# A change to a kernel

A Trainium2 kernel in Tile for eight cores. Each change is traced through the code before it is run; then its result is given, and at the end why.

## The inputs

From the reference program:

~~~python
kernel_name = 'mk_audio_tower_d1_tok_audfeat512_r4_ba0586'
~~~

The reference program's inputs, by name, type and shape, before any split over the cores:

~~~text
x: bfloat16 [16, 8008, 1]
L0_tok_W: bfloat16 [128, 64]
L0_tok_pos_embed: bfloat16 [1, 250, 128]
L0_attn_A: bfloat16 [2, 128, 16]
L0_attn_D_skip: bfloat16 [2, 128]
L0_attn_WB: bfloat16 [2, 128, 16]
L0_attn_bB: bfloat16 [2, 16]
L0_attn_WC: bfloat16 [2, 128, 16]
L0_attn_bC: bfloat16 [2, 16]
L0_attn_Wdt: bfloat16 [2, 128, 128]
L0_attn_bdt: bfloat16 [2, 128]
L0_attn_Wlin: bfloat16 [2, 128, 128]
L0_attn_blin: bfloat16 [2, 128]
L0_attn_Wdec: bfloat16 [128, 128]
L0_attn_bdec: bfloat16 [128]
L0_ffn_Wr: bfloat16 [128, 8]
L0_ffn_br: bfloat16 [8]
L0_ffn_W1: bfloat16 [8, 128, 512]
L0_ffn_b1: bfloat16 [8, 512]
L0_ffn_W2: bfloat16 [8, 512, 128]
L0_ffn_b2: bfloat16 [8, 128]
~~~

## The kernel

This version passes the check below. Parts that the changes do not touch are left out, as marked.

~~~python
from concourse import mybir, bass
from concourse.masks import make_identity
from concourse.mybir import AluOpType as ALU, ActivationFunctionType as ACT
BF = mybir.dt.bfloat16
HF = mybir.dt.float16
F32 = mybir.dt.float32
L = 249
P = 125
LP = 2 * P
D, N, E, FF = 128, 16, 8, 512
NG = 16
XL = 8008
def input_shard_spec():
    return {"x": (("core_a", "core_b", "hbm"), None, None)}
class Plan:
# ... lines 16 to 22 stand in the diff
            self.readers.setdefault(k, []).append(t["n"])
        for k in w:
            t["deps"].update(self.readers.pop(k, ()))
            if k in self.writer:
# ... lines 27 to 85 stand in the diff
    out = outs[0]
    V, S, G, T = nc.vector, nc.scalar, nc.gpsimd, nc.tensor
    x, pos = ins["x"], ins["L0_tok_pos_embed"]
    def dram(t, offset, ap):
        a = t[tuple(slice(None) for _ in t.shape)]
        return bass.AP(a.tensor, offset, ap)
    with tc.sbuf_pool(name="const", bufs=1) as cp, tc.sbuf_pool(name="work", bufs=1) as wp, \
            tc.psum_pool(name="ps", bufs=1) as pp, tc.tile_pool(name="dr", bufs=1, space=bass.MemoryType.DRAM) as dp:
        def ct(shape, dt, name):
            return cp.tile(shape, dt, name=name)
        bufs_of = {"W": 4, "O": 1, "G": 1, "H": 1, "X": 1}
        def bank(shape, tag, name):
            return pp.tile(shape, F32, name=name, tag=tag, bufs=bufs_of[tag])
        S.preload_act_table_set("natural_log_exp_and_others")
# ... lines 100 to 102 left out
        ident = ct([128, 128], BF, "ident")
        make_identity(nc, ident[:])
        wdt = ct([D, 2, D], BF, "wdt")
        wlin = ct([D, 2, D], BF, "wlin")
        wb = ct([D, 2, N], BF, "wb")
        wc = ct([D, 2, N], BF, "wc")
        at = ct([D, 2, N], BF, "at")
        wdec = ct([D, D], BF, "wdec")
        vb = ct([2, 128], BF, "vb")
        vr = ct([8, 128], BF, "vr")
        w1 = ct([D, E, FF], BF, "w1")
        w1z = ct([D, E, FF], BF, "w1z")
        w1p = ct([D, E, FF], HF, "w1p")
        w2 = ct([128, E, 4, D], BF, "w2")
        b2r = ct([E, D], BF, "b2r")
        wr = ct([D, E], BF, "wr")
        wrz = ct([D, E], BF, "wrz")
        wrp = ct([D, E], HF, "wrp")
        bdr = ct([1, D], BF, "bdr")
        Q = nc.sync
# ... lines 123 to 127 left out
        Q.dma_start(out=xr[:, 0, :, :], in_=dram(x, 0, [[32, P], [32 * P, 2], [1, 64]]))
        Q.dma_start(out=post[:], in_=pos[0, :, :].rearrange("(q p) d -> p q d", q=2))
        Q.dma_start(out=wtok[:], in_=ins["L0_tok_W"][:, :])
        Q.dma_start(out=vb[:], in_=ins["L0_attn_bdt"][:, :])
        Q.dma_start(out=at[:], in_=ins["L0_attn_A"].rearrange("i k e -> k i e"))
        Q.dma_start(out=wdt[:], in_=ins["L0_attn_Wdt"].rearrange("i k e -> k i e"))
        Q.dma_start(out=xr[:P - 1, 1, :, :], in_=dram(x, XL, [[32, P - 1], [32 * P, 2], [1, 64]]))
        Q.dma_start(out=wb[:], in_=ins["L0_attn_WB"].rearrange("i k e -> k i e"))
        Q.dma_start(out=xr[P - 1:P, 1, 0, :], in_=dram(x, XL + 32 * (P - 1), [[32, 1], [1, 64]]))
        Q.dma_start(out=wc[:], in_=ins["L0_attn_WC"].rearrange("i k e -> k i e"))
        Q.dma_start(out=vr[4:6, :].rearrange("p (j n) -> p j n", n=N), in_=dram(ins["L0_attn_bB"], 0, [[N, 2], [0, 8], [1, N]]))
        Q.dma_start(out=vr[6:8, :].rearrange("p (j n) -> p j n", n=N), in_=dram(ins["L0_attn_bC"], 0, [[N, 2], [0, 8], [1, N]]))
        Q.dma_start(out=vr[0:2, :], in_=ins["L0_attn_D_skip"][:, :])
        Q.dma_start(out=vr[2:4, :], in_=ins["L0_attn_blin"][:, :])
        def load_up(e):
            W = ins["L0_ffn_W1"]
            Q.dma_start(out=w1[1:, e:e + 2, :], in_=dram(W, e * D * FF + FF, [[FF, D - 1], [D * FF, 2], [1, FF]]))
            Q.dma_start(out=w1z[1:, e:e + 2, :], in_=dram(W, e * D * FF, [[0, D - 1], [D * FF, 2], [1, FF]]))
# ... lines 146 to 162 stand in the diff
        z = ct([128, 248], BF, "z")
        G.memset(z[:], 0.0)
        G.memset(z[:, 120:128], 1.0)
        G.affine_select(out=z[:, 120:128], in_=z[:, 120:128], compare_op=ALU.is_ge, fill=0.0, base=0,
                        pattern=[[-16, 8]], channel_multiplier=1)
        G.affine_select(out=z[:, 120:128], in_=z[:, 120:128], compare_op=ALU.is_ge, fill=0.0, base=15,
                        pattern=[[16, 8]], channel_multiplier=-1)
        NA = 4
        a_t = [ct([128, 4, L], F32, f"a{k}") for k in range(NA)]
        a_l = [ct([128, 8, P], F32, f"al{k}") for k in range(4)]
        for a in a_t + a_l:
            G.memset(a[:, :, 0:1], 0.0)
        yb = [[ct([128, LP], HF, f"yb{i}{b}") for b in range(2)] for i in range(2)]
        rb = [[ct([128, LP], HF, f"rb{i}{b}") for b in range(2)] for i in range(2)]
        xn2 = [ct([P, 2, D], HF, f"xn2{b}") for b in range(2)]
        for i in range(2):
            G.memset(xn2[i][:, :, 0:1], 1.0)
            for b in range(2):
                G.memset(rb[i][b][:, L:], 0.0)
        sela = ct([128, 2, 128, N], BF, "sela")
        wbrep = ct([D, 2, 8, N], BF, "wbrep")
        wcrep = ct([D, 2, 8, N], BF, "wcrep")
        cols = ct([128, 8], F32, "cols")
        bdt = ct([128, 2], F32, "bdt")
        nbdt = ct([128, 2], F32, "nbdt")
        dgd = ct([128, 2, 128], BF, "dgd")
        wf = ct([D, D], HF, "wf")
        brow = ct([1, D], HF, "brow")
        blb = ct([128, 1], BF, "blb")
        wlt = ct([D, D], BF, "wlt")
        wt = ct([64, D], BF, "wt")
        xt = ct([64, 2, 2, P], BF, "xt")
# ... lines 195 to 204 stand in the diff
            return 0.065 + 0.00104 * n
        def vcost(n):
            return 0.07 + 0.00052 * n
        def acost(n, ptr=0):
            return 0.052 + 0.000833 * n + 0.093 * ptr
        def gcost(n):
            return 0.01 + 0.00217 * n
        def psum(key, tag, shape, name):
            R[key] = bank(shape, tag, name)
            return R[key]
        def matmul_px(b):
            px = psum(("px", b), "W", [64, 2, P], "px")
            for q in range(2):
                mm(px[:, q, :], xr[:, b, q, :], ident[:P, :P], q == 0, q == 1)
        def matmul_pw():
            T.matmul(psum("pw", "G", [64, D], "pw")[:], lhsT=wtok[:], rhs=ident[:], start=True, stop=True)
        def tok(h, b, close):
            for q in range(2):
                mm(h[:, q, :], xt[:, b, q, :], wt[:], q == 0, False)
            mm(h.rearrange("p q d -> p (q d)"), ident[:P, :P], post[:].rearrange("p q d -> p (q d)"), False, close)
# ... lines 225 to 247 left out
        def s0_part(k):
            V.tensor_copy(s0[:, 64 * k:64 * k + 64], ident[:, 64 * k:64 * k + 64].unsqueeze(2).to_broadcast([128, 64, N]))
        def sel(i, g):
            V.tensor_tensor(sela[:, i, g * 8:g * 8 + 32], s0[:, g * 8:g * 8 + 32], at[:, i].unsqueeze(1).to_broadcast([128, 32, N]), ALU.mult)
        add("T", 0.12, -10, matmul_pw, w=["pw"], alloc=[("G", "pw")], after=11.4)
        add("S", 0.16, -10, lambda: S.copy(wt[:], R["pw"][:]), r=["pw"], w=["wt"], uses=["pw"])
        for b in range(2):
            k = ("px", b)
            add("T", 0.21, -10 + 3 * b, lambda b=b: matmul_px(b), w=[k], alloc=[("W", k)], after=(11.0, 13.5)[b])
            add("V", 0.33, -10 + 3 * b, lambda b=b: V.tensor_copy(xt[:, b], R["px", b][:]), r=[k], w=[("xt", b)], uses=[k])
            def h1(b=b):
                tok(psum(("h1", b), "HX"[b], [P, 2, D], "h1")[:], b, True)
            add("T", 0.55, -10 + 3 * b, h1, r=[("xt", b), "wt"], w=[("h1", b)], alloc=[("HX"[b], ("h1", b))])
            ln_tasks(f"t{b}", lambda b=b: R["h1", b], (0, 1), xn[b], 0, -9 + 3 * b, ("h1", b), ("h1", b), ("xn", b))
            def py(b=b):
                p = psum(("py", b), "W", [128, 512], "py")
                for q in range(2):
                    mm(p[:, q * P:q * P + P], xn[b][:, q, :], ident[:P, :P], q == 0, q == 1)
            add("T", 0.42, -9 + 3 * b, py, r=[("xn", b)], w=[("py", b)], alloc=[("W", ("py", b))])
            add("S", 0.26, -9 + 3 * b, lambda b=b: S.copy(yb[0][b][:], R["py", b][:, :LP]), r=[("py", b)], w=[("y", 0, b)], uses=[("py", b)])
        for k in range(2):
# ... lines 269 to 277 stand in the diff
        def f():
            V.tensor_copy(bdt[:], R["pvb"][:])
            V.tensor_scalar(nbdt[:], bdt[:], -1.0, 30.0, ALU.mult, ALU.add)
        add("V", 0.26, -9.2, f, r=["pvb"], w=["bdt"], uses=["pvb"])
        def f():
            T.matmul(psum("pv", "O", [128, 8], "pv")[:], lhsT=vr[:], rhs=ident[:8, :8], start=True, stop=True)
        add("T", 0.11, -8, f, w=["pv"], alloc=[("O", "pv")], after=16.3)
        add("V", 0.08, -8, lambda: V.tensor_copy(cols[:], R["pv"][:]), r=["pv"], w=["cols"], uses=["pv"])
        for k, (wsrc, wdst) in enumerate(((wb, wbrep), (wc, wcrep))):
            add("G", 0.34, -9, lambda a=wsrc, c=wdst: G.tensor_copy(c[:], a[:].unsqueeze(2).to_broadcast([D, 2, 8, N])), w=[("wrep", k)], after=14.0 + 0.6 * k)
        for i in range(2):
            add("G", 0.58, (-7, 5)[i], lambda i=i: G.tensor_scalar(dgd[:, i, :], ident[:], cols[:, i:i + 1], None, ALU.mult), r=["cols"], w=[("dgd", i)])
            for g in range(0, 16, 4):
                add("V", 0.34, (-8 if g == 0 else -3) if i == 0 else 3 + g / 4, lambda i=i, g=g: sel(i, g), r=[("s0", g // 8)], w=[("sela", i, g // 4)], after=13.3)
# ... lines 292 to 333 stand in the diff
                    T.matmul(psum(kk, "W", [128, 512], "pbc")[:, :L], lhsT=wrep[:, i].rearrange("k j n -> k (j n)"), rhs=yv, start=True, stop=True)
# ... lines 335 to 388 stand in the diff
                        pu = psum(uk, "W", [128, 512], "pu")
# ... lines 390 to 402 stand in the diff
                    if h == 0:
# ... lines 404 to 414 stand in the diff
                        R["ht", s] = wide("ht", 4, ng, n)
# ... lines 416 to 423 stand in the diff
                    if x == 0:
                        R["hc", s] = wide("hc", 4, ng, n)
                    {"G": G, "V": V}[eng].tensor_tensor(R["hc", s][:, k:k1, c0:], R["ht", s][:, k:k1, c0:], cb[:, lo:hi].unsqueeze(1).to_broadcast([128, k1 - k, hi - lo]), ALU.mult)
                m = (k1 - k) * (hi - lo)
                dep = [("ht", s, k * parts // ng)] + ([("ht", s, 1)] if k1 > ng // 2 and parts == 2 else [])
                add(eng, gcost(m) if eng == "G" else vcost(m), s, f, r=dep + [("bc", 1, i, b)] + ([("hc", s, 0)] if x else []) * 0, w=[("hc", s, x)], uses=[("htr", s)] + ([("hcr", s)] if x else []), alloc=[("hc", ("hcr", s))] if x == 0 else [])
            for x, (eng, k, k1) in enumerate(cuts):
                def f(k=k, k1=k1, x=x):
                    if s % 4 == 0 and x == 0:
                        psum(("po", i, b), "O", [128, 512], "po")
                        mm(R["po", i, b][:, :L], dgd[:, i, :], yv, True, False)
                    po = R["po", i, b]
                    for c in range(k, k1):
# ... lines 437 to 444 stand in the diff
        def jt(j, shape, name, dt=F32):
            return wp.tile(shape, dt, name=f"{name}_{j[0]}{j[1]}")
        def head_pre(b, pr):
            def f():
                h2 = psum(("h2", b), "HX"[b], [P, 2, D], "h2")
                tok(h2[:], b, False)
                mm(h2[:], ones[:, :P], brow[:].unsqueeze(1).to_broadcast([1, 2, D]), False, False)
            add("T", 0.65, pr, f, r=[("xt", b), "wt", "wf"], w=[("h2", b, 0), ("h2", b, 1)], alloc=[("HX"[b], ("h2", b))])
        def job(j, hp, mp, last):
            b, q0, n = j
            qs = range(q0, q0 + n)
            hk = ("h2", b)
            hq = [("h2", b, q) for q in qs]
            nm = f"{b}{q0}"
            jc = WARM
            def h2s():
                return R[hk][:, q0:q0 + n, :]
# ... lines 462 to 468 stand in the diff
                pq = psum(("pq", nm), "G", [128, 512], "pq")
                for k, q in enumerate(qs):
                    mm(pq[:, k * P:k * P + P], xn2[b][:, q, :], ident[:P, :P], k == 0, k == n - 1)
            add("T", 0.1 * n, hp, f, r=[("xn2", nm)], w=[("pq", nm)], alloc=[("G", ("pq", nm))])
            xm = jt(j, [128, n * P], "xm", HF)
            add("S", acost(n * P), hp, lambda: S.copy(xm[:], R["pq", nm][:, :n * P]), r=[("pq", nm)], w=[("xm", nm)], uses=[("pq", nm)])
            rp = hp + 0.3
            def f():
                pr = psum(("pr", nm), "G", [P, n, E], "pr")
                for k in range(n):
# ... lines 479 to 485 stand in the diff
                    V.max(mx[:, k, :], lg[:, k, :])
            add("V", 0.08 * n, rp, f, r=[("lg", nm)], w=[("mx", nm)])
            def f():
                V.tensor_tensor(ex[:], lg[:], mx[:, :, 0:1].to_broadcast([P, n, E]), ALU.subtract)
                V.tensor_tensor(mk[:], lg[:], mx[:, :, 1:2].to_broadcast([P, n, E]), ALU.is_ge)
            add("V", 0.17, rp, f, r=[("lg", nm), ("mx", nm)], w=[("ex", nm), ("mk", nm)])
            add("S", 0.11, rp, lambda: S.activation(ex[:], ex[:], ACT.Exp), r=[("ex", nm)], w=[("ex", nm)])
            add("V", 0.09, rp, lambda: V.reduce_sum(sm[:], ex[:], axis=mybir.AxisListType.X), r=[("ex", nm)], w=[("sm", nm)])
# ... lines 494 to 514 stand in the diff
                    def f(c=c, pk=pk, w1v=w1v):
                        ph = psum(pk, "W", [128, 512], "ph")
# ... lines 517 to 542 stand in the diff
            mine = jt(j, [P, n, D], "mine", BF)
            every = jt(j, [P, 8, n, D], "every", BF)
            add("S", acost(n * D), mp + 0.9, lambda: S.copy(mine[:], h2s()), r=hq + [("h2j", nm)], w=[("mine", nm)], uses=[hk])
            def f():
                with tc.collective(replica_groups=[list(range(8))], shared_outs=[every[:]], sems=1) as cc:
                    (recv,) = cc.sems
                    cc.remote_dma_broadcast_einops(every[:].rearrange("p r q d -> p r (q d)"), mine[:].rearrange("p q d -> p (q d)"), remote_sem=recv, repeat="R p f -> S p R f")
                    cc.wait_inc(recv, 16, acquire=[every[:]])
                ob = out.rearrange("(r b) l d -> b l r d", b=2)[b]
                for k, q in enumerate(qs):
# ... lines 553 to 581 stand in the diff
~~~

## The check

Each version is built for the chip and then run in the instruction-level simulator with its race detector on. The run must end, and the outputs must be finite and agree with the reference within bounds. A version can fail by a data race, a semaphore race, a deadlock, NaN or inf, wrong values, a read of memory that it has not written, or a refusal by the build. The simulator fills memory that was never written with NaN and refuses most reads of bytes that still belong to an earlier tile. Tile gives a tile its slot at its first write; tiles of one tag take their slots in the order in which the code first writes them, while other ready work may be reordered; a deadlock over slots is found when the kernel is built. The race detector takes semaphore waits and drains, with what follows from them, as order. Queue order serves between TensorE's matmuls and transposes, except in the row-tile case below; on another engine it does not order a compute instruction's write after an earlier compute instruction's read, whatever the distance. It also counts as data races, when nothing orders them, two engines on one PSUM bank and 32-partition quadrant, reads included; two matmuls from different row tiles of one tiling mode into one bank and quadrant; and two Pool instructions in which different Q7 cores both read or both write the same 16 partitions, the cores being counted from each operand's start partition. A wait on an engine's compute instruction covers its earlier compute instructions. Most reads of SBUF or PSUM bytes last written under another tensor's name are refused, padding included.

## Change 1, to the kernel above

~~~diff
--- before.py
+++ after.py
@@ -16,7 +16,8 @@
     def __init__(self, rings):
         self.rings, self.tasks, self.writer, self.readers, self.allocs, self.users = rings, [], {}, {}, {t: [] for t in rings}, {}
     def add(self, eng, cost, prio, fn, r=(), w=(), alloc=(), uses=(), lag=0.0, after=0.0):
-        t = dict(eng=eng, cost=cost, prio=prio, fn=fn, deps=set(), lag=lag, after=after, n=len(self.tasks), ring=[])
+        engs = eng if isinstance(eng, dict) else {eng: cost}
+        t = dict(engs=engs, eng=None, any=isinstance(eng, dict), prio=prio, fn=fn, deps=set(), lag=lag, after=after, n=len(self.tasks), ring=list(alloc))
         for k in r:
             if k in self.writer:
                 t["deps"].add(self.writer[k])
@@ -27,59 +28,67 @@
                 t["deps"].add(self.writer[k])
             self.writer[k] = t["n"]
         t["deps"].discard(t["n"])
-        for tag, key in alloc:
-            a = self.allocs[tag]
-            t["ring"].append((tag, key))
-            a.append(key)
+        for _, key in alloc:
             self.users[key] = [t["n"]]
         for key in uses:
             self.users[key].append(t["n"])
         self.tasks.append(t)
     def run(self):
-        free, start, end, order = {}, {}, {}, []
+        tasks, free, start, end = self.tasks, {}, {}, {}
         taken = {tag: [] for tag in self.rings}
-        todo = list(range(len(self.tasks)))
-        def ready(t):
-            at = max(free.get(t["eng"], 0.0), t["after"])
+        todo = list(range(len(tasks)))
+        def gate(u, eng, raw):
+            o = tasks[u]
+            if o["eng"] == eng:
+                return end[u] + (0.0 if eng == "T" or not raw else 0.12) + o["lag"]
+            return end[u] + 0.2 + o["lag"]
+        def ready(t, eng):
+            at = max(free.get(eng, 0.0), t["after"])
             for d in t["deps"]:
                 if d not in end:
                     return None
-                o = self.tasks[d]
-                same = o["eng"] == t["eng"]
-                at = max(at, end[d] + o["lag"] + ((0.0 if t["eng"] == "T" else 0.12) if same else 0.2))
+                at = max(at, gate(d, eng, True))
             for tag, key in t["ring"]:
                 k = len(taken[tag]) - self.rings[tag]
                 if k >= 0:
                     for u in self.users[taken[tag][k]]:
                         if u not in end:
                             return None
-                        at = max(at, end[u] + (0.0 if self.tasks[u]["eng"] == t["eng"] else 0.2))
+                        at = max(at, gate(u, eng, False))
             return at
         while todo:
+            cands = {}
+            for n in todo:
+                t = tasks[n]
+                if any(d not in end for d in t["deps"]):
+                    continue
+                for eng, cost in t["engs"].items():
+                    at = ready(t, eng)
+                    if at is not None:
+                        cands.setdefault(eng, []).append((at, t["prio"], n, cost))
+            assert cands, [tasks[n]["prio"] for n in todo[:20]]
             best = None
-            first = {}
-            for n in todo:
-                t = self.tasks[n]
-                at = ready(t)
-                if at is None:
-                    continue
-                first.setdefault(t["eng"], []).append((at, t["prio"], n))
-            assert first, [self.tasks[n]["prio"] for n in todo[:20]]
-            for eng, c in first.items():
-                lo = min(a for a, _, _ in c)
-                at, prio, n = min((p, a, n) for a, p, n in c if a <= lo + 0.05)[1], 0, min((p, a, n) for a, p, n in c if a <= lo + 0.05)[2]
-                if best is None or at < best[0]:
-                    best = (at, n)
-            at, n = best
-            t = self.tasks[n]
-            start[n], end[n] = at, at + t["cost"]
-            free[t["eng"]] = end[n]
+            for eng, c in cands.items():
+                lo = min(a for a, *_ in c)
+                pick = min((x for x in c if x[0] <= lo + 0.05), key=lambda x: (x[1], x[0], x[2]))
+                for x in sorted(c, key=lambda x: (x[1], x[0], x[2])):
+                    if x[1] >= pick[1] - 0.2:
+                        break
+                    if x[0] < pick[0] + 0.5 * pick[3]:
+                        pick = x
+                        break
+                if best is None or (pick[0], pick[0] + pick[3]) < best[:2]:
+                    best = (pick[0], pick[0] + pick[3], pick[2], eng)
+            at, fin, n, eng = best
+            t = tasks[n]
+            t["eng"], start[n], end[n] = eng, at, fin
+            free[eng] = fin
             for tag, key in t["ring"]:
                 taken[tag].append(key)
-            order.append(n)
             todo.remove(n)
-        for n in sorted(order, key=lambda n: (start[n], n)):
-            self.tasks[n]["fn"]()
+        for n in start:
+            t = tasks[n]
+            t["fn"](t["eng"]) if t["any"] else t["fn"]()
         return start, end
 def kernel(tc, ins, outs):
     nc = tc.nc
@@ -146,17 +155,6 @@
         Q.dma_start(out=w1[0:1, :, :], in_=dram(ins["L0_ffn_b1"], 0, [[E * FF, 1], [1, E * FF]]))
         load_up(0)
         load_up(2)
-        Q.dma_start(out=wlin[:], in_=ins["L0_attn_Wlin"].rearrange("i k e -> k i e"))
-        Q.dma_start(out=wdec[:], in_=ins["L0_attn_Wdec"][:, :])
-        Q.dma_start(out=bdr[:], in_=dram(ins["L0_attn_bdec"], 0, [[D, 1], [1, D]]))
-        load_up(4)
-        load_up(6)
-        Q.dma_start(out=wr[1:, :], in_=ins["L0_ffn_Wr"][1:, :])
-        Q.dma_start(out=wr[0:1, :], in_=dram(ins["L0_ffn_br"], 0, [[E, 1], [1, E]]))
-        Q.dma_start(out=wrz[1:, :], in_=dram(ins["L0_ffn_Wr"], 0, [[0, D - 1], [1, E]]))
-        Q.dma_start(out=b2r[:], in_=ins["L0_ffn_b2"][:, :])
-        for e in range(0, E, 2):
-            Q.dma_start(out=w2[:, e:e + 2, :, :], in_=ins["L0_ffn_W2"][e:e + 2].rearrange("e (p c) d -> p e c d", c=4))
         s0 = ct([128, 128, N], BF, "s0")
         ones = ct([1, 128], BF, "ones")
         G.memset(ones[:], 1.0)
@@ -195,10 +193,10 @@
         EN = mybir.EngineType
         uscr = [[dp.tile([8, NG, L], HF, name=f"uscr{i}{b}") for b in range(2)] for i in range(2)]
         R = {}
-        pl_ = Plan({"W": 4, "O": 1, "G": 1, "H": 1, "X": 1, "at": NA, "al": 4, "pro": 2, "ue4": 8, "bt": 3, "ht": 4, "hc": 4,
-                    "te2": 4, "te1": 4})
+        pl_ = Plan({"W": 4, "O": 1, "G": 1, "H": 1, "X": 1, "ue4": 6, "ue8": 4, "bt": 3, "ht": 4, "hc": 4, "te": 6, "hh": 20})
         add = pl_.add
-        COLD, WARM = 0.000835, 0.00044
+        WARMUP = 384
+        COLD, WARM = 0.000835, 0.000525
         def mm(out_, lhsT, rhs, start, stop):
             T.matmul(out_, lhsT=lhsT, rhs=rhs, start=start, stop=stop, skip_group_check=True)
         def pcost(n):
@@ -269,9 +267,24 @@
             add("V", 0.6, -8.5, lambda k=k: s0_part(k), w=[("s0", k)], after=10.6)
         for k in range(4):
             def zero(k=k):
-                V.memset(w1z[0:1, 2 * k:2 * k + 2, :].rearrange("p e f -> p (e f)"), 0.0)
-            add("V", 0.54, -5 if k < 2 else 0.5, zero, w=[("w1z", k)], after=11)
-        add("V", 0.02, -4, lambda: V.memset(wrz[0:1, :], 0.0), w=["wrz"], after=11)
+                G.memset(w1z[0:1, 2 * k:2 * k + 2, :].rearrange("p e f -> p (e f)"), 0.0)
+            add("G", 1.0, -8, zero, w=[("w1z", k)], after=11)
+        add("G", 0.03, -8, lambda: G.memset(wrz[0:1, :], 0.0), w=["wrz"], after=11)
+        def load(cost, prio, fn, after, key):
+            add("Q", cost, prio, fn, w=[key], lag=2.2, after=after)
+        load(0.45, 0.1, lambda: Q.dma_start(out=wlin[:], in_=ins["L0_attn_Wlin"].rearrange("i k e -> k i e")), 20.5, "wlin")
+        load(0.45, 0.2, lambda: Q.dma_start(out=wdec[:], in_=ins["L0_attn_Wdec"][:, :]), 20.5, "wdec")
+        load(0.45, 0.3, lambda: Q.dma_start(out=bdr[:], in_=dram(ins["L0_attn_bdec"], 0, [[D, 1], [1, D]])), 20.5, "bdr")
+        load(1.6, 2.4, lambda: load_up(4), 20.5, ("w1", 4))
+        load(1.6, 2.5, lambda: load_up(6), 20.5, ("w1", 6))
+        def f():
+            Q.dma_start(out=wr[1:, :], in_=ins["L0_ffn_Wr"][1:, :])
+            Q.dma_start(out=wr[0:1, :], in_=dram(ins["L0_ffn_br"], 0, [[E, 1], [1, E]]))
+            Q.dma_start(out=wrz[1:, :], in_=dram(ins["L0_ffn_Wr"], 0, [[0, D - 1], [1, E]]))
+            Q.dma_start(out=b2r[:], in_=ins["L0_ffn_b2"][:, :])
+        load(1.6, 2.6, f, 20.5, "wr")
+        for e in range(0, E, 2):
+            load(0.8, 2.7, lambda e=e: Q.dma_start(out=w2[:, e:e + 2, :, :], in_=ins["L0_ffn_W2"][e:e + 2].rearrange("e (p c) d -> p e c d", c=4)), 20.5, ("w2", e))
         def f():
             T.matmul(psum("pvb", "O", [128, 2], "pvb")[:], lhsT=vb[:], rhs=ident[:2, :2], start=True, stop=True)
         add("T", 0.11, -9.5, f, w=["pvb"], alloc=[("O", "pvb")], after=12.6)
@@ -292,42 +305,44 @@
         add("V", 0.07, 3, lambda: V.tensor_copy(blb[:], cols[:, 3:4]), r=["cols"], w=["blb"])
         def f():
             T.matmul(psum("pwl", "G", [D, D], "pwl")[:], lhsT=wlin[:, 1, :], rhs=ident[:], start=True, stop=True)
-        add("T", 0.11, 3, f, w=["pwl"], alloc=[("G", "pwl")], after=26)
+        add("T", 0.11, 3, f, r=["wlin"], w=["pwl"], alloc=[("G", "pwl")])
         add("S", 0.16, 3, lambda: S.copy(wlt[:], R["pwl"][:]), r=["pwl"], w=["wlt"], uses=["pwl"])
         def f():
             p = psum("pwf", "H", [D, 2, D], "pwf")
             mm(p[:, 0, :], wlt[:], wdec[:], True, True)
             mm(p[0:1, 1, :], blb[:], wdec[:], False, False)
             mm(p[0:1, 1, :], ones[:, :1], bdr[:], False, True)
-        add("T", 0.33, 3.1, f, r=["wlt", "blb"], w=["pwf"], alloc=[("H", "pwf")])
+        add("T", 0.33, 3.1, f, r=["wlt", "blb", "wdec", "bdr"], w=["pwf"], alloc=[("H", "pwf")])
         def f():
             S.copy(wf[:], R["pwf"][:, 0, :])
             S.copy(brow[:], R["pwf"][0:1, 1, :])
         add("S", 0.32, 3.1, f, r=["pwf"], w=["wf"], uses=["pwf"])
-        add("G", 0.16, 8.5, lambda: G.tensor_tensor(wrp[:], wr[:], wrz[:], ALU.subtract), r=["wrz"], w=["wrp"], after=40)
+        add("G", 0.16, 8.5, lambda: G.tensor_tensor(wrp[:], wr[:], wrz[:], ALU.subtract), r=["wrz", "wr"], w=["wrp"])
         for e in range(E):
-            add("G", 1.11, -6 if e < 4 else 2 * e - 4, lambda e=e: G.tensor_tensor(w1p[:, e, :], w1[:, e, :], w1z[:, e, :], ALU.subtract),
-                r=[("w1z", e // 2)], w=[("w1p", e)], after=19.5 if e < 4 else 30)
+            add("G", 1.11, -6 if e < 4 else e - 1.5, lambda e=e: G.tensor_tensor(w1p[:, e, :], w1[:, e, :], w1z[:, e, :], ALU.subtract),
+                r=[("w1z", e // 2), ("w1", e // 2 * 2)], w=[("w1p", e)], after=18.5 if e < 4 else 26)
         def prologue(i, b, pr):
             y = yb[i][b]
             yk = ("y", i, b)
             if i == 1:
                 def f():
                     T.matmul(psum(("pl", b), "G", [128, 512], "pl")[:, :LP], lhsT=wlin[:, 0, :], rhs=rb[0][b][:], start=True, stop=True)
-                add("T", 0.21, pr, f, r=[("rb", 0, b)], w=[("pl", b)], alloc=[("G", ("pl", b))])
+                add("T", 0.21, pr, f, r=[("rb", 0, b), "wlin"], w=[("pl", b)], alloc=[("G", ("pl", b))])
                 add("S", 0.35, pr, lambda: S.activation(y[:], R["pl", b][:, :LP], ACT.Identity, bias=cols[:, 2:3]), r=[("pl", b), "cols"], w=[yk], uses=[("pl", b)])
             yv = y[:, 0:L]
             k = ("pd", i, b)
             def f():
                 T.matmul(psum(k, "G", [128, 512], "pd")[:, :L], lhsT=wdt[:, i, :], rhs=yv, start=True, stop=True)
             add("T", 0.21, pr, f, r=[yk], w=[k], alloc=[("G", k)])
-            t = {n: wp.tile([128, L], d, name=f"{n}{b}" if d is F32 else f"{n}{i}{b}", tag=f"{n}{b}" if d is F32 else f"{n}{i}{b}") for n, d in (("rr", F32), ("ee", F32), ("ll", F32), ("dt", HF), ("u", HF), ("bb", HF), ("cb", HF))}
+            t = {n: wp.tile([128, L], d, name=f"{n}{i}{b}") for n, d in (("rr", F32), ("ee", F32), ("ll", F32), ("dt", HF), ("u", HF), ("bb", HF), ("cb", HF))}
             R["pro", i, b] = t
             add("S", 0.35, pr, lambda: S.activation(t["rr"][:], R[k][:, :L], ACT.Relu, bias=nbdt[:, i:i + 1], scale=-1.0), r=[k, "bdt"], w=[("rr", i, b)], uses=[k])
             add("S", 0.39, pr, lambda: S.activation(t["ee"][:], t["rr"][:], ACT.Exp, bias=c30[:, 0:1], scale=-1.0), r=[("rr", i, b)], w=[("ee", i, b)])
             add("S", 0.3, pr, lambda: S.activation(t["ll"][:], t["ee"][:], ACT.Ln, bias=1.0), r=[("ee", i, b)], w=[("ll", i, b)])
-            add("V", 0.39, pr, lambda: V.scalar_tensor_tensor(t["dt"][:], R[k][:, :L], bdt[:, i:i + 1], t["ll"][:], ALU.add, ALU.max), r=[k, ("ll", i, b)], w=[("dt", i, b)], uses=[k])
-            add("V", 0.2, pr, lambda: V.tensor_tensor(t["u"][:], t["dt"][:], yv, ALU.mult), r=[("dt", i, b), yk], w=[("u", i, b)])
+            def f():
+                V.scalar_tensor_tensor(t["dt"][:], R[k][:, :L], bdt[:, i:i + 1], t["ll"][:], ALU.add, ALU.max)
+                V.tensor_tensor(t["u"][:], t["dt"][:], yv, ALU.mult)
+            add("V", 0.71, pr, f, r=[k, ("ll", i, b), yk, "bdt"], w=[("dt", i, b), ("u", i, b)], uses=[k])
             for n, (wrep, dst, c) in enumerate(((wbrep, t["bb"], 4), (wcrep, t["cb"], 6))):
                 kk = ("pbc", n, i, b)
                 def f(wrep=wrep, kk=kk):
@@ -335,54 +350,52 @@
                 add("T", 0.21, pr + (0.3, 1)[n], f, r=[yk, ("wrep", n)], w=[kk], alloc=[("W", kk)])
                 add("S", 0.35, pr + (0.3, 1)[n], lambda dst=dst, c=c, kk=kk: S.activation(dst[:], R[kk][:, :L], ACT.Identity, bias=cols[:, c + i:c + i + 1]), r=[kk, "cols"], w=[("bc", n, i, b)], uses=[kk])
             src = uscr[i][b][:]
-            ng = 8 if (i, b) == (1, 1) else 4
-            first = {(0, 0): 3, (0, 1): 1, (1, 0): 1, (1, 1): 0}[i, b]
-            add("Q", 0.05, pr, lambda: Q.dma_start(out=src.rearrange("j g l -> g j l"), in_=t["u"][:]), r=[("u", i, b)], w=[("uscr", i, b)], lag=2.0)
-            for s in range(first, NG // ng):
+            ng = 8 if i else 4
+            add("Q", 0.05, pr, lambda: Q.dma_start(out=src.rearrange("j g l -> g j l"), in_=t["u"][:]), r=[("u", i, b)], w=[("uscr", i, b)], lag=3.3)
+            for s in range(2 if (i, b) == (0, 0) else 0, NG // ng):
                 key = ("ue", i, b, s)
                 tag = f"ue{ng}"
-                def f(s=s, key=key):
-                    R[key] = wp.tile([128, ng, L], HF, name=f"ue{ng}", tag=f"ue{ng}", bufs=(2 if ng == 8 else 8))
+                def f(s=s, key=key, tag=tag):
+                    R[key] = wp.tile([128, ng, L], HF, name=tag, tag=tag, bufs=4 if ng == 8 else 6)
                     Q.dma_start(out=R[key][:].rearrange("p g l -> p (g l)"), in_=bass.AP(src.tensor, src.offset + s * ng * L, [[NG * L, 8], [0, N], [1, ng * L]]))
-                add("Q", 0.45, pr, f, r=[("uscr", i, b)], w=[key], alloc=[("ue4", key)] if ng == 4 else [], lag=2.3 if ng == 4 else 3.2)
+                add("Q", 0.78 * ng / 4, pr, f, r=[("uscr", i, b)], w=[key], alloc=[(tag, key)], lag=2.1)
         def wide(tag, bufs, ng, n):
             return wp.tile([128, 8 * P], HF, name=tag, tag=tag, bufs=bufs)[:, :ng * n].rearrange("p (g c) -> p g c", g=ng)
         def step(s):
-            late = s >= 12
-            i, b, g0 = (s // 8, (s // 4) % 2, (s % 4) * 4) if not late else (1, 1, (s % 2) * 8)
+            late = s >= 8
+            i, b = s // 8, (s // 4) % 2
+            g0 = (s % 2) * 8 if late else (s % 4) * 4
             t = R["pro", i, b]
             dt, u, bb, cb, yv = t["dt"], t["u"], t["bb"], t["cb"], yb[i][b][:, 0:L]
             w = 4 if late else 2
             ng = 2 * w
-            second = s >= 14
+            second = late and s % 4 >= 2
             lo = P if second else 0
             hi = (L if second else P) if late else L
             n = P if late else L
             c0 = 1 if second else 0
             m0 = n - 1
-            a = a_l[s - 12] if late else a_t[s % NA]
-            parts = {0: 2, 13: 2, 15: 2}.get(s, 1)
-            if late:
-                src = {12: None, 13: ("ue", 1, 1, 1), 14: ("ue", 1, 1, 0), 15: ("ue", 1, 1, 1)}[s]
-            else:
-                src = ("ue", i, b, s % 4) if s in (3, 5, 6, 7, 9, 10, 11) else None
-            byd = src is not None
-            if not byd:
-                src = ("ue", "pe", s)
-            ring = [("ue4", src)] if not late else []
+            a = a_l[s % 4] if late else a_t[s % NA]
+            parts = 2 if s in (0, 15) else 1
+            byd = s > 1
+            src = ("ue", i, b, s % 2 if late else s % 4) if byd else ("ue", "pe", s)
+            ring = [] if byd else [("ue4", src)]
+            ab = ("al" if late else "at", s % 4)
+            pec = COLD if s < 2 else WARM
             for h in range(2):
                 k = h * w
                 pk = ("pa", s, h)
                 def f(k=k, pk=pk):
                     pa = psum(pk, "W", [128, 512], "pa")
+                    if 2 <= s < 10:
+                        mm(pa[:, :WARMUP], ident[:], s0[:].rearrange("d c n -> d (c n)")[:, :WARMUP], True, True)
                     for m in range(w):
                         g = g0 + k + m
                         mm(pa[:, m * m0:m * m0 + m0], sela[:, i, g * 8:g * 8 + 8, :].rearrange("d j n -> d (j n)"), dt[:, lo + 1 - c0:hi], m == 0, m == w - 1)
-                add("T", w * m0 * COLD, s - 2.2, f, r=[("dt", i, b)] + [("sela", i, (g0 + k) // 4)], w=[pk], alloc=[("W", pk)])
+                add("T", (w * m0 + (WARMUP if 2 <= s < 10 else 0)) * pec, s - 2.2, f, r=[("dt", i, b)] + [("sela", i, (g0 + k) // 4)], w=[pk], alloc=[("W", pk)])
                 def f(k=k, pk=pk):
                     S.activation(a[:, k:k + w, 1:], R[pk][:, :w * m0].rearrange("p (g l) -> p g l", g=w), ACT.Exp)
-                add("S", acost(w * m0), s - 2.2, f, r=[pk], w=[("a", s, h)], uses=[pk] + ([("at", s)] if h and not late else []),
-                    alloc=[("at", ("at", s))] if h == 0 and not late else [])
+                add("S", acost(w * m0), s - 2.2, f, r=[pk], w=[("a", s, h), ab + (h,)], uses=[pk])
                 if not byd:
                     uk = ("pu", s, h)
                     def f(k=k, uk=uk):
@@ -390,13 +403,12 @@
                         for m in range(w):
                             g = g0 + k + m
                             mm(pu[:, m * n:m * n + n], s0[:, g * 8:g * 8 + 8, :].rearrange("d j n -> d (j n)"), u[:, :n], m == 0, m == w - 1)
-                    add("T", w * n * COLD, s - 2.1, f, r=[("u", i, b), ("s0", (g0 + k) // 8)], w=[uk], alloc=[("W", uk)])
+                    add("T", w * n * pec, s - 2.1, f, r=[("u", i, b), ("s0", (g0 + k) // 8)], w=[uk], alloc=[("W", uk)])
                     def f(k=k, uk=uk, h=h):
                         if h == 0:
-                            tg = "ueL" if late else "ue4"
-                            R[src] = wp.tile([128, ng, n], HF, name=tg, tag=tg, bufs=1 if late else 8)
+                            R[src] = wp.tile([128, ng, n], HF, name="ue4", tag="ue4", bufs=6)
                         S.copy(R[src][:, k:k + w, :], R[uk][:, :w * n].rearrange("p (g l) -> p g l", g=w))
-                    add("S", acost(w * n), s - 2.1, f, r=[uk] + ([("uep", s, 0)] if h else []), w=[("uep", s, h)], uses=[uk] + ([src] if h and not late else []), alloc=ring if h == 0 else [])
+                    add("S", acost(w * n), s - 2.1, f, r=[uk] + ([("uep", s, 0)] if h else []), w=[("uep", s, h)], uses=[uk] + ([src] if h else []), alloc=ring if h == 0 else [])
             q = ng // parts
             for h in range(parts):
                 def f(h=h):
@@ -404,11 +416,11 @@
                         R["bt", s] = wide("bt", 3, ng, n)
                     V.tensor_tensor(R["bt", s][:, h * q:h * q + q, c0:], R[src][:, h * q:h * q + q, lo:hi], bb[:, lo:hi].unsqueeze(1).to_broadcast([128, q, hi - lo]), ALU.mult)
                 dep = [src] if byd else ([("uep", s, h)] if parts == 2 else [("uep", s, 0), ("uep", s, 1)])
-                add("V", vcost(q * (hi - lo)), s - 1.05, f, r=dep + [("bc", 0, i, b)], w=[("bt", s, h)], uses=([src] if not late else []) + ([("btr", s)] if h else []), alloc=[("bt", ("btr", s))] if h == 0 else [])
+                add("V", vcost(q * (hi - lo)), s - 1.05, f, r=dep + [("bc", 0, i, b)], w=[("bt", s, h)], uses=[src] + ([("btr", s)] if h else []), alloc=[("bt", ("btr", s))] if h == 0 else [])
                 if second:
                     def f(h=h):
                         V.tensor_copy(R["bt", s][:, h * q:h * q + q, 0], R["ht", s - 2][:, h * q:h * q + q, P - 1])
-                    add("V", 0.075, s - 0.55, f, r=[("bt", s, h)] + [("ht", s - 2, x) for x in range(2)], w=[("bt", s, h)], uses=[("btr", s), ("htr", s - 2)])
+                    add("V", 0.075, s - 0.55, f, r=[("bt", s, h)] + [("ht", s - 2, 0)], w=[("bt", s, h)], uses=[("btr", s), ("htr", s - 2)])
             for h in range(parts):
                 def f(h=h):
                     if h == 0:
@@ -416,8 +428,8 @@
                     z0, z1 = h * q, h * q + q
                     V.tensor_tensor_scan(R["ht", s][:, z0:z1].rearrange("p g c -> p (g c)"), a[:, z0:z1].rearrange("p g l -> p (g l)"),
                                          R["bt", s][:, z0:z1].rearrange("p g c -> p (g c)"), 0.0, ALU.mult, ALU.add)
-                add("V", 0.049 + 0.002083 * q * n, s, f, r=([("a", s, h)] if parts == 2 else [("a", s, 0), ("a", s, 1)]) + [("bt", s, h), ("ord", s - 1)], w=[("ht", s, h), ("ord", s)],
-                    uses=([("at", s)] if not late else []) + [("btr", s)] + ([("htr", s)] if h else []), alloc=[("ht", ("htr", s))] if h == 0 else [])
+                add("V", 0.049 + 0.002083 * q * n, s, f, r=([("a", s, h)] if parts == 2 else [("a", s, 0), ("a", s, 1)]) + [("bt", s, h), ("ord", s - 1)] + [ab + (x,) for x in range(2)], w=[("ht", s, h), ("ord", s)],
+                    uses=[("btr", s)] + ([("htr", s)] if h else []), alloc=[("ht", ("htr", s))] if h == 0 else [])
             cuts = [("G", 0, w), ("G", w, ng)] if s != 15 else [("G", 0, 3), ("V", 3, 8)]
             for x, (eng, k, k1) in enumerate(cuts):
                 def f(eng=eng, k=k, k1=k1, x=x):
@@ -437,8 +449,8 @@
                         g = g0 + c
                         mm(po[:, lo:hi], z[:, 120 - 8 * g:248 - 8 * g], R["hc", s][:, c, c0:], False, g == NG - 1)
                 fi = s % 4 == 0 and x == 0
-                add("T", ((k1 - k) * (hi - lo) + (L if fi else 0)) * COLD, s + 0.3, f, r=[("hc", s, x), ("dgd", i)], w=[("po", i, b, second)], uses=[("hcr", s)] + ([] if fi else [("po", i, b)]), alloc=[("O", ("po", i, b))] if fi else [])
-            if s in (3, 7, 11, 13, 15):
+                add("T", ((k1 - k) * (hi - lo) + (L if fi else 0)) * pec, s + 0.3, f, r=[("hc", s, x), ("dgd", i)], w=[("po", i, b, second)], uses=[("hcr", s)] + ([] if fi else [("po", i, b)]), alloc=[("O", ("po", i, b))] if fi else [])
+            if s in (3, 7) or late and s % 2:
                 def f():
                     S.activation(rb[i][b][:, lo:hi], R["po", i, b][:, lo:hi], ACT.Relu)
                 add("S", acost(hi - lo), s + 0.3, f, r=[("po", i, b, second)], w=[("rb", i, b, second) if late else ("rb", i, b)], uses=[("po", i, b)])
@@ -462,7 +474,7 @@
             def f():
                 for q in qs:
                     mm(R[hk][:, q, :], rb[1][b][:, q * P:q * P + P], wf[:], False, True)
-            add("T", 0.1 * n, hp, f, r=["wf", ("rb", 1, b, bool(q0)) if b else ("rb", 1, b)], w=hq, uses=[hk])
+            add("T", 0.1 * n, hp, f, r=["wf", ("rb", 1, b, bool(q0))], w=hq, uses=[hk])
             add("T", 0, hp, lambda: None, r=hq, w=[("h2j", nm)])
             ln_tasks("m" + nm, lambda: R[hk], list(qs), xn2[b], 1, hp, ("h2j", nm), hk, ("xn2", nm))
             def f():
@@ -479,7 +491,8 @@
                     mm(pr[:, k, :], xm[:, k * P:k * P + P], wrp[:], k == 0, k == n - 1)
             add("T", 0.1, rp, f, r=[("xm", nm), "wrp"], w=[("pr", nm)], alloc=[("G", ("pr", nm))])
             lg, mx, ex, mk = jt(j, [P, n, E], "lg"), jt(j, [P, n, 8], "mx"), jt(j, [P, n, E], "ex"), jt(j, [P, n, E], "mk")
-            sm, cw = jt(j, [P, n], "sm"), jt(j, [P, n, E], "cw", HF)
+            sm, cw = jt(j, [P, n], "sm"), jt(j, [P, n, E], "cw")
+            cwh = jt(j, [P, n, E], "cwh", HF)
             add("V", 0.08, rp, lambda: V.tensor_copy(lg[:], R["pr", nm][:]), r=[("pr", nm)], w=[("lg", nm)], uses=[("pr", nm)])
             def f():
                 for k in range(n):
@@ -494,21 +507,21 @@
             add("G", 0.13, rp, lambda: G.tensor_tensor(mk[:], mk[:], ex[:], ALU.mult), r=[("ex", nm), ("mk", nm)], w=[("mk", nm)])
             add("V", 0.08, rp, lambda: V.reciprocal(sm[:], sm[:]), r=[("sm", nm)], w=[("sm", nm)])
             add("G", 0.13, rp, lambda: G.tensor_tensor(cw[:], mk[:], sm[:].unsqueeze(2).to_broadcast([P, n, E]), ALU.mult), r=[("mk", nm), ("sm", nm)], w=[("cw", nm)])
+            add("G", 0.05, rp + 0.1, lambda: G.tensor_copy(cwh[:], cw[:]), r=[("cw", nm)], w=[("cwh", nm)])
             cwt = jt(j, [E, n, P], "cwt", HF)
             def f():
                 pc = psum(("pc", nm), "G", [E, n, P], "pc")
                 for k in range(n):
-                    mm(pc[:, k, :], cw[:, k, :], ident[:P, :P], k == 0, k == n - 1)
-            add("T", 0.12, rp + 0.5, f, r=[("cw", nm)], w=[("pc", nm)], alloc=[("G", ("pc", nm))])
+                    mm(pc[:, k, :], cwh[:, k, :], ident[:P, :P], k == 0, k == n - 1)
+            add("T", 0.12, rp + 0.5, f, r=[("cwh", nm)], w=[("pc", nm)], alloc=[("G", ("pc", nm))])
             add("S", acost(n * P), rp + 0.5, lambda: S.copy(cwt[:], R["pc", nm][:]), r=[("pc", nm)], w=[("cwt", nm)], uses=[("pc", nm)])
             def f():
                 for k, q in enumerate(qs):
                     mm(R[hk][:, q, :], cwt[:, k, :], b2r[:], False, True)
-            add("T", 0.1 * n, mp + 0.35, f, r=[("cwt", nm)] + hq, w=hq + [("h2j", nm)], uses=[hk])
+            add("T", 0.1 * n, mp + 0.35, f, r=[("cwt", nm), "wr"] + hq, w=hq + [("h2j", nm)], uses=[hk])
             w = 4 // n
             for e in range(E):
-                hh = wp.tile([128, 4, n * P], HF, name="hh", tag=f"hh{n}", bufs=8 * (3 - n))
-                R["hh", j, e] = hh
+                hk_ = ("hh", nm, e)
                 w1v = w1p[:, e, :].rearrange("d (p c) -> d c p", c=4)
                 for x, c in enumerate(range(0, 4, w)):
                     pk = ("ph", nm, e, x)
@@ -517,26 +530,31 @@
                         for m in range(w):
                             mm(ph[:, m * n * P:(m + 1) * n * P], w1v[:, c + m, :], xm[:], m == 0, m == w - 1)
                     add("T", 500 * jc, mp + 0.1 * e, f, r=[("xm", nm), ("w1p", e)], w=[pk], alloc=[("W", pk)])
-                    eng = relu_engine(j, e, x)
-                    def f(c=c, pk=pk, hh=hh, eng=eng):
-                        dst = hh[:, c:c + w, :].rearrange("f c t -> f (c t)")
+                    def f(eng, e=e, pk=pk):
+                        hh = wp.tile([128, 4, P], HF, name="hh", tag="hh", bufs=20)
+                        R["hh", j, e] = hh
+                        dst = hh[:].rearrange("f c t -> f (c t)")
                         if eng == "V":
                             V.tensor_scalar(dst, R[pk][:, :4 * P], 0.0, None, ALU.max)
                         else:
                             S.activation(dst, R[pk][:, :4 * P], ACT.Relu)
-                    add(eng, 0.468 if eng == "S" else 0.585, mp + 0.1 * e, f, r=[pk], w=[("hh", nm, e, x)], uses=[pk])
+                    add({"S": 0.468, "V": 0.585}, 0, mp + 0.1 * e, f, r=[pk], w=[hk_], uses=[pk], alloc=[("hh", hk_)])
                 pk = ("pe", nm, e)
-                def f(e=e, pk=pk, hh=hh):
+                def f(e=e, pk=pk):
+                    hh = R["hh", j, e]
                     pe = psum(pk, "W", [P, n, D], "pe")
                     for c in range(4):
                         for k in range(n):
                             mm(pe[:, k, :], hh[:, c, k * P:k * P + P], w2[:, e, c, :], c == 0 and k == 0, c == 3 and k == n - 1)
-                add("T", n * 4 * 0.056, mp + 0.1 * e + 0.25, f, r=[("hh", nm, e, x) for x in range(n)], w=[pk], alloc=[("W", pk)])
-                def f(e=e, pk=pk):
-                    te = wp.tile([P, n, D], HF, name="te", tag=f"te{n}", bufs=4)
+                add("T", n * 4 * 0.056, mp + 0.1 * e + 0.25, f, r=[hk_, ("w2", e // 2 * 2)], w=[pk], alloc=[("W", pk)], uses=[hk_])
+                def f(eng, e=e, pk=pk):
+                    te = wp.tile([P, n, D], HF, name="te", tag="te", bufs=6)
                     R["te", j, e] = te
-                    V.tensor_tensor(te[:], R[pk][:], cw[:, :, e:e + 1].to_broadcast([P, n, D]), ALU.mult)
-                add("V", pcost(n * D), mp + 0.1 * e + 0.25, f, r=[pk, ("cw", nm)], w=[("te", nm, e)], uses=[pk], alloc=[(f"te{n}", ("te", nm, e))])
+                    if eng == "V":
+                        V.tensor_tensor(te[:], R[pk][:], cw[:, :, e:e + 1].to_broadcast([P, n, D]), ALU.mult)
+                    else:
+                        S.activation(te[:, 0, :], R[pk][:, 0, :], ACT.Identity, scale=cw[:, 0, e:e + 1])
+                add({"V": pcost(n * D), "S": 0.26}, 0, mp + 0.1 * e + 0.25, f, r=[pk, ("cw", nm)], w=[("te", nm, e)], uses=[pk], alloc=[("te", ("te", nm, e))])
                 def f(e=e):
                     mm(h2s(), ident[:P, :P], R["te", j, e][:], False, True)
                 add("T", n * 0.056, mp + 0.1 * e + 0.4, f, r=[("te", nm, e)], w=hq + [("h2j", nm)], uses=[hk, ("te", nm, e)])
@@ -553,29 +571,27 @@
                     m = P - q
                     (Q if k == 0 or not last else S).dma_start(out=ob[q * P:q * P + m], in_=every[:m, :, k, :])
             add("G", 3.0, mp + 0.9, f, r=[("mine", nm)], w=[("out", nm)])
-        J0, J1, J2 = (0, 0, 2), (1, 0, 1), (1, 1, 1)
-        def relu_engine(j, e, x):
-            if j == J0:
-                return "V" if e >= 6 and x else "S"
-            return "V" if e % 3 == 2 else "S"
         prologue(0, 0, -7)
-        prologue(0, 1, 0)
+        prologue(0, 1, -2.5)
         for s in range(0, 4):
             step(s)
         prologue(1, 0, 4)
         for s in range(4, 8):
             step(s)
         prologue(1, 1, 8)
-        for s in range(8, 12):
+        for s in range(8, 10):
             step(s)
-        head_pre(0, 11.5)
-        job(J0, 12.5, 20, False)
+        head_pre(0, 9.5)
+        job((0, 0, 1), 10.3, 20, False)
+        for s in range(10, 12):
+            step(s)
+        job((0, 1, 1), 12.3, 21, False)
         for s in range(12, 14):
             step(s)
         head_pre(1, 13)
-        job(J1, 14.5, 21, False)
+        job((1, 0, 1), 14.3, 22, False)
         for s in range(14, 16):
             step(s)
-        job(J2, 16, 22, True)
+        job((1, 1, 1), 16, 23, True)
         with tc.manual_schedule(engines={EN.PE, EN.DVE, EN.Activation, EN.Pool}):
             pl_.run()
~~~

### Trace

1. Hunks in order.
   - `Plan.add`: takes a dict of engines; `ring=list(alloc)`.
   - `Plan.run`: picks per engine with look-ahead, binds the engine late, and calls functions in selection order.
   - Loads of `wlin`, `wdec`, `bdr`, `w1` 4..7, `wr`, `wrz`, `b2r`, `w2` move into planned "Q" tasks.
   - Rings: `ue4` 6, `ue8` 4, `te` 6, `hh` 20; `at`, `al`, `pro` dropped; `WARMUP=384`.
   - `w1z`/`wrz` row-0 memsets go from V to G.
   - Prologue: F32 tiles named per `i` and `b`; the `dt` and `u` operations share one task; `ue` loads change.
   - `step`: `late` starts at 8; `a_l[s % 4]`; warm-up matmul into `pa`.
   - `job`: F32 `cw`, new `cwh`; `hh` and `te` tiles made inside tasks; S or V chosen by the plan; four jobs of n=1.

2. Planner. Can emission order put a reader before its writer? `for n in start` follows insertion, and a task is inserted only once `any(d not in end ...)` is false. For rings, `k = len(taken[tag]) - self.rings[tag]` demands that every user of the k-th key be in `end`, and keys before k were demanded earlier. Every slot wait therefore points to a task already emitted, and emission order is a legal order for all slots. PSUM is W 4 plus O, G, H, X, which is 8 banks. No slot cycle arises.

3. Late binding. `t["fn"](t["eng"])` is called only when `any`; the two dict tasks are `def f(eng, e=e, pk=pk)`. `gate` reads `o["eng"]` only for finished tasks, where it is set. This closes.

4. Moved loads: is each reader declared? `pwl` has `r=["wlin"]`; `pl` has "wlin"; `pwf` has "wdec" and "bdr". `wrp` has "wrz" (memset) and "wr" (DMA of rows 1.. and row 0 of `wr`). The `b2r` matmul has "wr". `w1p` for e=0 asks ("w1",0), which has no writer in the plan, but `load_up(0)` and `load_up(2)` still stand before it. e=4,5 ask ("w1",4) and e=6,7 ask ("w1",6), both planned. `pe` asks ("w2", e//2*2): 0, 2, 4, 6, all planned. Each write is traced before its read, so Tile adds the semaphores.

5. Pool memsets. `w1z[0:1, 2k:2k+2]` is partition 0, start 0; the DMA writes `w1z[1:]`, which is disjoint. The Trainium skill warns that Pool program order does not order different Q7 cores. Partition 0 belongs to core 0 both in the memset and in the later `tensor_tensor`, whose operands also start at 0, and Tile adds waits for the dependency. No two cores share a 16-partition group.

6. Step shapes. s=2: w=2, m0=248, 496 columns. s=8: lo=0, hi=125, `dt[:,1:125]` is 124, four groups make 496. s=10: second, lo=125, c0=1, `dt[:,125:249]` is 124. `a[:,k:k+w,1:]` is 124 wide; column 0 keeps its zero because no step writes it. s=12 reuses `a_l[0]` after s=8; the scan declares reads of `ab + (x,)`, and Tile orders the real accesses.

7. Carry. s=10 copies `R["ht", 8][..., P-1]` into `bt` column 0; s=15 copies from 13, whose parts is now 1, so `("ht", s - 2, 0)` covers all of it. `htr` of s-2 lists the copy as a user, so the ring of 4 holds it. Values stay right.

8. Broadcast sources. s=0,1 use PE copies; s=2,3 use ("ue",0,0,2..3), loaded from `range(2, 4)`; 4..7 use (0,1,0..3); 8 and 10 use (1,0,0), 9 and 11 use (1,0,1), likewise 12..15. `ue8` has four tiles in four slots. `ue4` has eight in six, freed by `uses=[src]`. All keys are added before `step` uses them.

9. Warm-up. Does `mm(pa[:, :WARMUP], ident, s0..., True, True)` spoil `pa`? The next matmul, m=0, has start true. The Trainium skill's PSUM page says such a matmul clears the whole bank's written-bits, so m=0 overwrites and m≥1 overwrites clear columns; 384 is less than 496, so no warm-up column survives. It reads s0 columns c<24 with no declared key. s0 part 0 has priority -8.5 and precedes part 1 by number; `sela` for s=2 needs ("s0",1). The write comes first.

10. `po`. s=9 closes columns 0..124, then S reads them into `rb` while s=10 writes 125.. of the same bank. That is one engine pair on one bank; Tile serializes it. Key ("rb",1,b,second) matches the job's `bool(q0)` for both b. `rb` column 249 is zeroed at the start.

11. Jobs. n=1, w=4: `range(0,4,4)` gives x=0 alone, and `ph` is 500 columns. `hh` [128,4,125] equals `R[pk][:, :500]`. Jobs (0,0,1) and (0,1,1) share the H bank as disjoint q columns, with no start flag after `head_pre`, so bits are not cleared. Names made by `jt` carry b and q0, so no `jt` tile is shared. H passes from h1 to `pwf` to h2 through its ring.

12. `te` on S: `scale=cw[:, 0, e:e + 1]` is a [125,1] F32 operand in SBUF, written by Pool before it (`("cw", nm)`). Input is PSUM, output HF in SBUF; this is legal for ScalarE. n=1 makes index 0 complete. `cwh` is the HF operand of `pc`, written by `G.tensor_copy` and declared.

13. Space. F32 prologue tiles add 6 × 996 = 5976 bytes. `ue` moves from 15936+7968+2000 to 11952+15936, adding 1984. `hh` falls from 32000 to 20000 and `te` from 3072 to 1536. The listed changes shrink the total.

14. `hc`: x=1 does not depend on x=0 (`* 0`), yet `R["hc", s]` is made by x=0. Could x=1 be emitted first? For s<15 both are G with equal priority and x=0 numbered first; only a binding `hc` ring would delay x=0, four steps back. At s=15, x=0 is on G and x=1 on V. Counting from the end of scan 14: G frees near 0.2+2×1.086=2.37; V can start near 2.42+0.12=2.54. G leads by about 0.17 unless another G task, such as a 3.0 `out` task, intrudes. The look-ahead prefers lower priority numbers within half a task, which helps but does not exclude it. The risk stays open; the full plan cannot be formed because `ln_tasks` is left out.

15. Collectives: four instead of three, each with its own `every` and one semaphore, in the same program on every core. The wait of 16 is unchanged, and nothing printed shares a semaphore between them.

16. Weighing. No certain fault was found. The riskiest new access is the undeclared read of s0 by the warm-up, closed by the `("s0", g // 8)` dependency behind `sela` and part 0's earlier place on V. The residual is the planner order at s=15, which would break the build, and the fourth collective. The forecast is a pass.

Verdict before the run: it passes the check (chance of passing: 75 in 100).

### Result

The version passed the check.

## Why change 1 passed

A near version deadlocked:

~~~text
concourse.bass_interp.DeadlockException: Deadlock detected!
Tile ue4_462 (needed by I-463, InstTensorCopy from kernel.py::411) is waiting for a slot of tag 'ue4' (without tag= or offset=, a tile's tag is its name) of pool 'work' (bufs=6); all of that tag's slots are held by ue4_429, ue4_431, ue4_447, ue4_449, ue4_451, ue4_453.
If the tiles on a line above must be live at the same time, raise bufs= for their tag or give some of them another tag.
Core 0, ins I-467, InstActivation from kernel.py::397 deadlocked waiting for instruction I-463, InstTensorCopy from kernel.py::411 to start in instruction I-467
[cut]
~~~

From that version to this one (the hunks that bear on the fault; 4 others are left out):

~~~diff
--- before.py
+++ after.py
@@ -87,5 +87,5 @@
                 taken[tag].append(key)
             todo.remove(n)
-        for n in range(len(tasks)):
+        for n in start:
             t = tasks[n]
             t["fn"](t["eng"]) if t["any"] else t["fn"]()
~~~

The fragile place is tag `ue4`: eight tiles, six slots. Two tiles are copies by step 0 and step 1; six are DMA loads, two from `prologue(0, 0)` and four from `prologue(0, 1)`. Both prologues are added before any step. The message shows a tile waiting while all its tag's slots are held; by the check's rules, first writes take slots in the order the code writes them.

`for n in start:` keeps it right. `start` is filled as `run` picks tasks, and `ready` refuses a tile while `if u not in end:` holds for any user of the tile whose slot it takes. The issued order is therefore one in which `ue4` can be shared.

The near version issued by `for n in range(len(tasks))`, discarding that order. The six loads came first, matching the six holders `ue4_429`, `ue4_431`, `ue4_447` to `ue4_453`. Then `I-463`, the copy into a seventh tile `ue4_462`, had no slot. The holders are read by the `bt` products of steps 2 to 7, which task order issues on VectorE after step 0's, and step 0's needs `ue4_462`; the rest of the message is cut. `I-467` waits for `I-463` on ScalarE. The deadlock gives no program, so nothing reached a chip.

The trace in hindsight. The forecast was right. Step 2 decided it: issue follows selection, and each slot's users are selected first. Step 8 supplied the count that matters, eight `ue4` tiles in six slots, though step 16 ranked the warm-up read of `s0` as the riskiest place instead.

One slip: step 1 lists "`hh` and `te` tiles made inside tasks" as altered; only `hh` moved, as `te` was already made inside its task. The sums in steps 6, 9, 13 and 14 recount correctly.

Step 14 left the order of the two `hc` products at s=15 open, with `ln_tasks` left out; the build got through, so `R["hc", s]` existed when needed. The pass also settles the doubt about the fourth collective in the simulator.

To carry over. When a planner models slot rings, check that instructions are issued in the order the planner selected, not in the order tasks were added. Count the tiles of each tag that task order would write before any of their readers.
